# A change to a kernel

A Trainium2 kernel in raw Bass for eight cores. Each change is traced through the code before it is run; then its result is given, and at the end why.

## The inputs

The reference program's inputs, by name, type and shape, before any split over the cores:

~~~text
dense_ctx: float32 [512, 16]
ids: int32 [512, 64]
tbl_0: float32 [12500, 16]
tbl_1: float32 [1000, 16]
tbl_2: float32 [1000, 16]
tbl_3: float32 [125000, 16]
tbl_4: float32 [12500, 16]
tbl_5: float32 [1250, 16]
tbl_6: float32 [12500, 16]
tbl_7: float32 [125000, 16]
tbl_8: float32 [1000, 16]
tbl_9: float32 [1250, 16]
tbl_10: float32 [125000, 16]
tbl_11: float32 [12500, 16]
tbl_12: float32 [1250, 16]
tbl_13: float32 [125000, 16]
tbl_14: float32 [1250, 16]
tbl_15: float32 [1000, 16]
tbl_16: float32 [1250, 16]
tbl_17: float32 [1250, 16]
tbl_18: float32 [12500, 16]
tbl_19: float32 [1000, 16]
tbl_20: float32 [12500, 16]
tbl_21: float32 [12500, 16]
tbl_22: float32 [12500, 16]
tbl_23: float32 [125000, 16]
tbl_24: float32 [1250, 16]
tbl_25: float32 [12500, 16]
tbl_26: float32 [125000, 16]
tbl_27: float32 [1000, 16]
tbl_28: float32 [1250, 16]
tbl_29: float32 [1000, 16]
tbl_30: float32 [125000, 16]
tbl_31: float32 [1250, 16]
tbl_32: float32 [125000, 16]
tbl_33: float32 [12500, 16]
tbl_34: float32 [125000, 16]
tbl_35: float32 [1000, 16]
tbl_36: float32 [1250, 16]
tbl_37: float32 [1000, 16]
tbl_38: float32 [12500, 16]
tbl_39: float32 [12500, 16]
tbl_40: float32 [1250, 16]
tbl_41: float32 [125000, 16]
tbl_42: float32 [125000, 16]
tbl_43: float32 [12500, 16]
tbl_44: float32 [1250, 16]
tbl_45: float32 [1000, 16]
tbl_46: float32 [12500, 16]
tbl_47: float32 [125000, 16]
tbl_48: float32 [12500, 16]
tbl_49: float32 [1000, 16]
tbl_50: float32 [125000, 16]
tbl_51: float32 [12500, 16]
tbl_52: float32 [12500, 16]
tbl_53: float32 [1000, 16]
tbl_54: float32 [12500, 16]
tbl_55: float32 [1250, 16]
tbl_56: float32 [1000, 16]
tbl_57: float32 [1000, 16]
tbl_58: float32 [1000, 16]
tbl_59: float32 [1250, 16]
tbl_60: float32 [12500, 16]
tbl_61: float32 [1250, 16]
tbl_62: float32 [1250, 16]
tbl_63: float32 [1000, 16]
W_top1: float32 [400, 512]
b_top1: float32 [512]
W_top2: float32 [512, 256]
b_top2: float32 [256]
W_top3: float32 [256, 1]
L0_rec_W0: float32 [4096, 128]
L0_rec_W1: float32 [8192, 128]
L0_rec_W2: float32 [8192, 128]
~~~

## The kernel

This version passes the check below. Parts that the changes do not touch are left out, as marked.

~~~python
from contextlib import ExitStack
import numpy as np
import concourse.bass as bass
from concourse import mybir
ALU = mybir.AluOpType
ACT = mybir.ActivationFunctionType
AX = mybir.AxisListType
F32 = mybir.dt.float32
F32R = mybir.dt.float32r
I32 = mybir.dt.int32
CORES = 8
P = 128
B = 512
S = B // CORES
F = 64
D = 16
N = 128
TS = P // D
TILES = S // TS
H1, H2 = 512, 256
BLOCK = 32
GROUPS = [[0], [1], [2, 3], [4, 5], [6, 7]]
NG = len(GROUPS)
GROUP_OF = {t: g for g, tiles in enumerate(GROUPS) for t in tiles}
WIDE = max(len(tiles) for tiles in GROUPS) * P
WIDTH = [len(tiles) * P for tiles in GROUPS]
LOOKUPS = [len(tiles) * TS // 2 for tiles in GROUPS]
LOOKUP0 = [sum(LOOKUPS[:g]) for g in range(NG)]
TURN = 4
NT0 = BLOCK // 2 + 1
WARMUP = 7
TURN_LEAD = 2
TURNED = [1, 2, 3, 4, 8, 12, 16]
ZBUFS = 9
ZHBUFS = 4
SPLIT = [
# ... lines 37 to 42 left out
POOL_PRODUCTS = [[] for _ in GROUPS]
SPLITS = [(g, n) for g in range(NG) for n in SPLIT[g]]
SPLIT_INDEX = {gn: e for e, gn in enumerate(SPLITS)}
Z_INDEX = {}
# ... lines 47 to 49 left out
POOL_Z = [sum(len(POOL_PRODUCTS[h]) for h in range(g)) for g in range(NG + 1)]
DVE_Z = [g * NT0 - POOL_Z[g] for g in range(NG + 1)]
QUAD = 4
QUADS = F // QUAD
SLOTS = TILES * QUADS
YBANKS = 5
TMPS = 4
ROLES = [
# ... lines 58 to 66 left out
ROLE = "".join(ROLES)
FIRST_D = [t * QUADS + ROLES[t].index("D") for t in range(TILES)]
ADD_LAG = 3
CHUNKS = 8
CH = F // CHUNKS
AHEAD = 3
WHOLE_QUADS = 11
EARLY = -1
HIGH_AT = [-1, -1, -1, -1, -1, 0, 7, 9]
LOW_AT = [-1, -1, 0, 3, 1, 6, 9, 11]
HIGH_ORDER = sorted(range(CHUNKS), key=lambda c: HIGH_AT[c])
LOW_ORDER = sorted(range(CHUNKS), key=lambda c: LOW_AT[c])
HIGH0_AFTER = 3
BASE1_AT = 0
PRODUCTS0_AFTER = 7
W0_SUM1_AFTER = 6
def spread(g, head, tail):
    first, last = GROUPS[g - 1][0] * QUADS + head, (GROUPS[g - 1][-1] + 1) * QUADS - tail
    return [first + j * (last - first) // (STEPS - 1) for j in range(STEPS)]
LO_LAG, L0_LAG = 2, 5
STEPS = NT0 + L0_LAG
HEAD = [None, 5, 1, 5, 0]
TAIL = [None, 5, 5, 5, 5]
STEP_SLOT = [None] + [spread(g, HEAD[g], TAIL[g]) for g in range(1, NG)]
POOL_LEAD = 2
POOL_PRODUCTS_AT = {}
# ... lines 93 to 96 left out
HALVES = 5
HALVES_SLOT = [None] + [GROUPS[g][0] * QUADS - HALVES for g in range(1, NG)]
XT_AT = [None, 4, 1, 5, 0]
XT_SLOT = [None] + [GROUPS[g - 1][0] * QUADS + XT_AT[g] for g in range(1, NG)]
FOLD_SLOTS = [7, 8, 9, 10]
H1_SLOT = 11
G_SLOT = 13
BD_SLOT = 12
SH = S // 2
LIN1_BEFORE = 1
H1_BEFORE = 0
L2_FROM = 126
L2_STEP = 5
COLS = P // SH
LOOKUP_FROM = {2: 0, 3: 12, 4: 30}
LOOKUP_SLOT = {}
# ... lines 113 to 115 left out
EARLY_LOOKUPS = [(g, k) for g in range(NG) if g not in LOOKUP_FROM for k in range(LOOKUPS[g])]
def acc_ops():
    ops = [(k, 0, k) for k in range(SLOTS) if ROLE[k] == "D"]
    ops += [(v_slot(k), 1, k) for k in range(SLOTS) if ROLE[k] == "V"]
    return [k for _, _, k in sorted(ops)]
def v_slot(k):
    return min(k + ADD_LAG, (k // QUADS + 1) * QUADS - 1)
ACC_INDEX = {k: e for e, k in enumerate(acc_ops())}
ACT_QUADS = [k for k in range(SLOTS) if ROLE[k] != "D"]
ACT_INDEX = {k: e for e, k in enumerate(ACT_QUADS)}
SECOND = [t * QUADS + ROLES[t].index("P") for t in range(TILES)]
POOL_QUADS = [k for k in range(SLOTS) if ROLE[k] == "P" and k not in SECOND]
CHAIN = {k: sum(m // QUADS == k // QUADS and m < k for m in POOL_QUADS) % 2 for k in POOL_QUADS}
CHAIN_INDEX = {k: sum(m < k and CHAIN[m] == CHAIN[k] for m in POOL_QUADS) for k in POOL_QUADS}
TMP_QUADS = [k for k in range(SLOTS) if ROLE[k] in "PV" and k not in SECOND]
TMP_INDEX = {k: e for e, k in enumerate(TMP_QUADS)}
CHUNKS_AT = {}
# ... lines 133 to 136 left out
W2_SLOT, W2_STEP = 34, 3
def accs_by(t):
    return sum(k < t * QUADS for k in ACC_INDEX)
def adds_by(t, chain):
    return sum(k < t * QUADS and CHAIN[k] == chain for k in POOL_QUADS)
def acts_by(t):
    return sum(k < t * QUADS for k in ACT_QUADS)
def tower(nc, tables, ids, mask, mask2, eye, eye2, eye4, w0a, w0b, w1, w2, dense, wt1, wt1d, bt1, wt2, bt2, wt3, y):
    with ExitStack() as ctx:
        def sb(name, shape, dt=F32):
            return ctx.enter_context(nc.sbuf_tensor(name, shape, dt))
        def psum(name, shape):
            return ctx.enter_context(nc.psum_tensor(name, shape, F32))
        def sem(name):
            return ctx.enter_context(nc.semaphore(name))
# ... lines 152 to 154 left out
        ident = sb("ident", [P, P])
# ... lines 156 to 158 left out
        mask_sb = sb("mask_sb", [P, TS])
        half_mask = sb("half_mask", [P, TS // 2])
# ... lines 161 to 164 left out
        w0 = sb("w0", [P, NT0, N])
# ... lines 166 to 170 left out
        gbuf = sb("gbuf", [P, F, S])
# ... lines 172 to 186 left out
        h1_lo = sb("h1_lo", [P, 2, N], F32R)
# ... lines 188 to 198 left out
        small = psum("small", [P, 512])
        ids_in = sem("ids_in")
        idx_ready = sem("idx_ready")
        lookups_issued = sem("lookups_issued")
        warmup_ready = sem("warmup_ready")
        ones_ready = sem("ones_ready")
        looked_up = [sem(f"looked_up{g}") for g in range(NG)]
        consts_in = sem("consts_in")
        w0_in = [sem("w0_in0"), sem("w0_in1")]
        w0_sum0, w0_sum1 = sem("w0_sum0"), sem("w0_sum1")
        w0_hi_ready = sem("w0_hi_ready")
        w0_lo_ready = sem("w0_lo_ready")
        w1_in = [sem(f"w1_in{c}") for c in range(CHUNKS)]
# ... lines 212 to 221 left out
        z_pool = sem("z_pool")
# ... lines 223 to 233 left out
        h1_hi_ready = sem("h1_hi_ready")
        h1_lo_ready = sem("h1_lo_ready")
        y_ready = sem("y_ready")
        act_quad = sem("act_quad")
        acc_half = sem("acc_half")
        pool_add = [sem("pool_add0"), sem("pool_add1")]
        fold = sem("fold")
        bd_ready = sem("bd_ready")
        g_ready = sem("g_ready")
        g_taken = sem("g_taken")
        l2_ready = sem("l2_ready")
        h2part_ready = sem("h2part_ready")
        h2turned = sem("h2turned")
        h2sum_ready = sem("h2sum_ready")
        lin1 = sem("lin1")
        hid1_act = sem("hid1_act")
# ... lines 250 to 256 left out
        w0b_sb = gbuf[:].rearrange("p i s -> p (i s)")[:, 0:(NT0 - 2) * N].rearrange("p (t n) -> p t n", n=N)
# ... lines 258 to 262 left out
            ((0, 1024, H2), (1024, 1152, P), (1152, 1408, S), (1408, 1536, P), (1536, 1792, N)))
        wt3_sb, hid2 = wt3_sb[:, 0, :], hid2[:, 0, :]
        bt2_sb = z_flat[0:1, 1792:1792 + H2]
        W0_PARTS = [(1, 6), (6, NT0 - 1)]
        l0acc, xt = l0bank[:, 0:WIDE], l0bank[:, WIDE:]
        g_halves = [gx[:, 0:TS // 2 * F], small[:, 512 - TS // 2 * F:]]
        l2_out = [l0bank[:, 0:N], gx[:, 0:N]]
        h2_out, lin2_out, y_out_bank = yq[:, YBANKS - 1, 0:S], small[:, 0:P], gx[0:1, 0:S]
# ... lines 271 to 273 left out
        TOP_LOADED = 16 * len(top_loads)
        block = ctx.enter_context(nc.Block())
        def raw_cols(g, rows):
            k = LOOKUP0[g]
            return raw[rows, k:k + LOOKUPS[g], :].rearrange("p k d -> p (k d)")
        def base_pieces(g):
            half, buf = WIDTH[g] // 2, g % 2
            pieces = []
            for h in range(2):
                cols, r0 = slice(h * half, (h + 1) * half), h * F
                pieces += [(xa[0:F, buf, cols], raw_cols(g, slice(r0, r0 + F))),
                           (xb[0:F, buf, cols], raw_cols(g, slice(r0, r0 + F))),
                           (xa[F:P, buf, cols], raw_cols(g, slice(r0, r0 + F))),
                           (xb[F:F + BLOCK, buf, cols], raw_cols(g, slice(r0 + BLOCK, r0 + F))),
                           (xb[F + BLOCK:P, buf, cols], raw_cols(g, slice(r0, r0 + BLOCK)))]
            return pieces
        def wait_product(engine, g, n):
            if n in POOL_PRODUCTS[g]:
                engine.wait_ge(z_pool, Z_INDEX[g, n] + 1)
            else:
                engine.wait_ge(z_ready, Z_INDEX[g, n] + 1)
        def make_product(engine, nc_engine, g, n, done):
            a, b = (0, TURN) if n == NT0 - 1 else (n // TURN, n % TURN)
            cols, zi = slice(0, WIDTH[g]), g * NT0 + n
            if n > 0 or g > 0:
                engine.wait_ge(turned, g * len(TURNED) + sum(m <= n for m in TURNED))
            if zi >= ZBUFS:
                engine.wait_ge(z_used, zi - ZBUFS + 1)
            in_a = xa_turned[:, a - 1, cols] if a else xa[:, g % 2, cols]
            in_b = xb_turned[:, b - 1, cols] if b else xb[:, g % 2, cols]
            nc_engine.tensor_tensor(z[:, zi % ZBUFS, cols], in_a, in_b, ALU.mult).then_inc(done, 1)
        def wait_base(engine, g):
            if g == 0:
                engine.wait_ge(base_act, 5)
                engine.wait_ge(base_dve, 5)
            elif g == 1:
                engine.wait_ge(base1_act, 10)
            else:
                engine.wait_ge(base_in[g], 16 * 10)
        def every_other_pair(ap, odd):
            return ap.rearrange("p (a b m) n -> p a b (m n)", b=2, m=2)[:, :, odd, :]
        def quads(sl):
            return sl.rearrange("p (m n) -> p m n", n=N)
        @block.sync
        def _(sp):
            sp.dma_start(ids_sb[:], ids).then_inc(ids_in, 16)
            for part, (a, b) in enumerate(W0_PARTS):
                first, last = (0 if part == 0 else a), (b if part == 0 else NT0)
                sp.dma_start(w0[:, first:last, :], w0a[:, first:last, :]).then_inc(w0_in[part], 16)
                sp.dma_start(w0b_sb[:, a - 1:b - 1, :], w0b[:, a - 1:b - 1, :]).then_inc(w0_in[part], 16)
            sp.dma_start(ident[:], eye).then_inc(consts_in, 16)
            sp.dma_start(mask_sb[:], mask).then_inc(consts_in, 16)
            sp.dma_start(half_mask[:], mask2).then_inc(consts_in, 16)
            sp.wait_ge(lookups_issued, 1)
            for c in range(CHUNKS):
                if c >= AHEAD:
                    sp.wait_ge(w1_in[c - AHEAD], 16)
                sp.dma_start(stage[c], w1[:, c * CH:(c + 1) * CH, :]).then_inc(w1_in[c], 16)
            def bring_base(g):
                sp.wait_ge(looked_up[g], 16 * LOOKUPS[g])
                sp.wait_ge(z_ready, DVE_Z[g - 1])
                if POOL_Z[g - 1] > 0:
                    sp.wait_ge(z_pool, POOL_Z[g - 1])
                sp.wait_ge(xt_ready, g - 1)
                for out, in_ in base_pieces(g):
                    sp.dma_start(out, in_).then_inc(base_in[g], 16)
            bring_base(2)
            sp.wait_ge(y_ready, WHOLE_QUADS)
            sp.wait_ge(w1_hi_ready, CHUNKS)
            sp.wait_ge(w1_lo_ready, len(LOW_ORDER))
            bring_base(3)
            for e, c in enumerate(range(0, F, CH)):
                sp.wait_ge(y_ready, W2_SLOT + e * W2_STEP)
                for odd in range(2):
                    sp.dma_start(every_other_pair(w2_sb[:, c:c + CH, :], odd), every_other_pair(w2[:, c:c + CH, :], odd)).then_inc(w2_in, 16)
            bring_base(4)
            sp.wait_ge(z_used, NG * NT0)
            for out, in_ in top_loads:
                sp.dma_start(out, in_).then_inc(top_in, 16)
            sp.wait_ge(y_in_sbuf, 1)
            sp.dma_start(y, y_sb[:]).then_inc(y_out, 16)
            sp.wait_ge(y_out, 16)
        @block.gpsimd
        def _(pool):
            def lookup(g, k):
                col = LOOKUP0[g] + k
                nc.gpsimd.indirect_dma_start(out=raw[:, col, :], out_offset=None, in_=tables,
                                             in_offset=bass.IndirectOffsetOnAxis(ap=idx[:, col:col + 1], axis=0)
                                             ).then_inc(looked_up[g], 16)
            def block_diagonal(t):
                g = GROUP_OF[t]
                pool.wait_ge(xs_ready, g + 1)
                pool.wait_ge(xs_hi_ready, g + 1)
                if t == GROUPS[g][0]:
                    tiles = slice(t, t + len(GROUPS[g]))
                    nc.gpsimd.tensor_tensor(xs_lo[:, tiles, :], xs[:, tiles, :], xs_hi[:, tiles, :].bitcast(F32),
                                            ALU.subtract).then_inc(xs_lo_ready, 1)
                if t >= 2:
                    pool.wait_ge(g_ready, t - 1)
                pool.wait_ge(xs_lo_ready, g + 1)
                for out, in_ in ((bd_hi, xs_hi), (bd_lo, xs_lo)):
                    nc.gpsimd.tensor_tensor(out[:, t % 2], in_[:, t:t + 1, :].bitcast(F32).to_broadcast([P, TS // 2, F]),
                                            half_mask[:].unsqueeze(2).to_broadcast([P, TS // 2, F]), ALU.mult).then_inc(bd_ready, 1)
            def add(k):
                t = k // QUADS
                chain = CHAIN[k]
                pool.wait_ge(act_quad, ACT_INDEX[k] + 1)
                if CHAIN_INDEX[k] > 0:
                    pool.wait_ge(pool_add[chain], 16 * CHAIN_INDEX[k])
                nc.gpsimd.dma_start(acc_p[:, t % 2, chain, :], tmp[:, TMP_INDEX[k] % TMPS, :], accum_op=ALU.add
                                    ).then_inc(pool_add[chain], 16)
            def w0_sum_second():
                a, b = W0_PARTS[1]
                pool.wait_ge(w0_in[1], 32)
                nc.gpsimd.tensor_tensor(w0[:, a:b, :], w0[:, a:b, :], w0b_sb[:, a - 1:b - 1, :], ALU.add).then_inc(w0_sum1, 1)
            pool.wait_ge(ids_in, 16)
            nc.gpsimd.tensor_tensor(idx[:], ids_sb[:, 0:S // 2], ids_sb[:, S // 2:].to_broadcast([P, S // 2]), ALU.add).then_inc(idx_ready, 1)
            pool.wait_ge(idx_ready, 1)
            for n, (g, k) in enumerate(EARLY_LOOKUPS):
                if n == LOOKUPS[0]:
                    nc.gpsimd.memset(y_sb[:], 0.0).then_inc(lookups_issued, 1)
                if n == W0_SUM1_AFTER:
                    w0_sum_second()
                if n == PRODUCTS0_AFTER:
                    for m in POOL_PRODUCTS[0]:
                        if m == POOL_PRODUCTS[0][0]:
                            wait_base(pool, 0)
                        make_product(pool, nc.gpsimd, 0, m, z_pool)
                lookup(g, k)
            pool.wait_ge(consts_in, 16 * 3)
            for s in range(SLOTS):
                if s % QUADS == BD_SLOT:
                    block_diagonal(s // QUADS)
                for g, n in POOL_PRODUCTS_AT.get(s, ()):
                    if n == POOL_PRODUCTS[g][0]:
                        wait_base(pool, g)
                    make_product(pool, nc.gpsimd, g, n, z_pool)
                for g, k in LOOKUP_SLOT.get(s, ()):
                    lookup(g, k)
                if s in CHAIN:
                    add(s)
            for g in range(NG):
                pool.wait_ge(looked_up[g], 16 * LOOKUPS[g])
        @block.scalar
        def _(act):
            def copy(out, in_, done):
                nc.scalar.activation(out, in_, ACT.Copy).then_inc(done, 1)
            def w1_high(c):
                act.wait_ge(w1_in[c], 16)
                copy(w1_hi[:, c * CH * N:(c + 1) * CH * N], stage[c].rearrange("p i n -> p (i n)"), w1_hi_ready)
            def high(g):
                act.wait_ge(z_used, (g + 1) * NT0)
                if g >= 2:
                    act.wait_ge(y_ready, (GROUPS[g - 2][-1] + 1) * QUADS)
                copy(h0_hi[:, g % 2, 0:WIDTH[g]], l0acc[:, 0:WIDTH[g]], h0_hi_ready)
            def x_out(g):
                act.wait_ge(xt_ready, g + 1)
                n = len(GROUPS[g])
                tiles, x = slice(GROUPS[g][0], GROUPS[g][0] + n), xt[:, 0:n * F].rearrange("p (t i) -> p t i", i=F)
                copy(xs[:, tiles, :], x, xs_ready)
                act.wait_ge(xs_ready, g + 1)
                copy(xs_hi[:, tiles, :], xs[:, tiles, :], xs_hi_ready)
            def z_high(g, n):
                i = SPLIT_INDEX[g, n]
                wait_product(act, g, n)
                if i >= ZHBUFS:
                    act.wait_ge(z_used, SPLITS[i - ZHBUFS][0] * NT0 + SPLITS[i - ZHBUFS][1] + 1)
                copy(z_hi[:, i % ZHBUFS, 0:WIDTH[g]], z[:, (g * NT0 + n) % ZBUFS, 0:WIDTH[g]], z_hi_ready)
            def scale(k):
                t, q = k // QUADS, k % QUADS
                if ROLE[k] == "F" or k == SECOND[t]:
                    act.wait_ge(xs_ready, GROUP_OF[t] + 1)
                    if t >= 2:
                        act.wait_ge(fold, 4 * (t - 2) + 2)
                    out = acc_p[:, t % 2, 0 if ROLE[k] == "F" else 1, :]
                else:
                    m = TMP_INDEX[k]
                    if m >= TMPS:
                        before = TMP_QUADS[m - TMPS]
                        if ROLE[before] == "P":
                            act.wait_ge(pool_add[CHAIN[before]], 16 * (CHAIN_INDEX[before] + 1))
                        else:
                            act.wait_ge(acc_half, 2 * ACC_INDEX[before] + 2)
                    out = tmp[:, m % TMPS, :]
                act.wait_ge(y_ready, k + 1)
                for m in range(QUAD):
                    i = q * QUAD + m
                    ins = nc.scalar.activation(out[:, m * N:(m + 1) * N], yq[:, k % YBANKS, m * N:(m + 1) * N], ACT.Copy,
                                               scale=xs[:, t, i:i + 1])
                ins.then_inc(act_quad, 1)
            def g_out(t):
                act.wait_ge(g_ready, t + 1)
                for half in range(2):
                    s0 = t * TS + half * TS // 2
                    copy(gbuf[:, :, s0:s0 + TS // 2].rearrange("p i s -> p s i"), g_halves[half].rearrange("p (s i) -> p s i", i=F),
                         g_taken)
            def h1_high(t):
                act.wait_ge(fold, 4 * t + 4)
                if t >= 2:
                    act.wait_ge(g_ready, t - 1)
                copy(h1_hi[:, t % 2, :], h1[:, t % 2, :], h1_hi_ready)
            act.wait_ge(looked_up[0], 16 * LOOKUPS[0])
            for out, in_ in base_pieces(0)[1::2]:
                copy(out, in_, base_act)
            x_out(0)
            for e, c in enumerate(HIGH_ORDER):
                if e == HIGH0_AFTER:
                    act.wait_ge(z_used, NT0)
                    copy(h0_whole[:], l0acc[:, 0:P], h0_whole_ready)
                    high(0)
                if HIGH_AT[c] == EARLY:
                    w1_high(c)
            for s in range(SLOTS):
# ... lines 487 to 490 left out
                if s == BASE1_AT:
                    act.wait_ge(looked_up[1], 16 * LOOKUPS[1])
                    for out, in_ in base_pieces(1):
                        copy(out, in_, base1_act)
                if s == W0_HI_SLOT:
                    act.wait_ge(w0_sum0, 1)
                    act.wait_ge(w0_sum1, 1)
                    copy(w0_hi[:], w0[:], w0_hi_ready)
                if ROLE[s] != "D":
                    scale(s)
# ... lines 501 to 512 left out
            h1_high(TILES - 1)
            act.wait_ge(l2_ready, 1)
            copy(h2part[:, 0, :], l2_out[0], h2part_ready)
            act.wait_ge(g_ready, TILES)
            copy(h1sum[:], small[:, 0:S], h2sum_ready)
            g_out(TILES - 1)
            act.wait_ge(l2_ready, 2)
            copy(h2part[:, 1, :], l2_out[1], h2part_ready)
            act.wait_ge(top_in, TOP_LOADED)
            for m in range(0, H1 // P, 2):
                act.wait_ge(lin1, m + 1)
                nc.scalar.activation(hid1[:, m, :], yq[:, m, 0:S], ACT.Relu, bias=bt1_sb[:, m:m + 1]).then_inc(hid1_act, 1)
        @block.vector
        def _(dve):
            def w0_sum_first():
                a, b = W0_PARTS[0]
                dve.wait_ge(w0_in[0], 32)
                nc.vector.tensor_tensor(w0[:, a:b, :], w0[:, a:b, :], w0b_sb[:, a - 1:b - 1, :], ALU.add).then_inc(w0_sum0, 1)
            def w1_low(c):
                cols = slice(c * CH * N, (c + 1) * CH * N)
                dve.wait_ge(w1_hi_ready, HIGH_ORDER.index(c) + 1)
                nc.vector.tensor_tensor(w1_lo[:, cols], stage[c].rearrange("p i n -> p (i n)"), w1_hi[:, cols].bitcast(F32),
                                        ALU.subtract).then_inc(w1_lo_ready, 1)
            def turn(g, n):
                cols = slice(0, WIDTH[g])
                if n < TURN:
                    out, in_, by = xb_turned[:, n - 1, cols], xb[:, g % 2, cols], n
                elif n == NT0 - 1:
                    out, in_, by = xb_turned[:, TURN - 1, cols], xb[:, g % 2, cols], n
                else:
                    out, in_, by = xa_turned[:, n // TURN - 1, cols], xa[:, g % 2, cols], -n
                nc.vector.stream_shuffle(out, in_, [(u + by) % BLOCK for u in range(BLOCK)]).then_inc(turned, 1)
            def product(g, n):
                if n == 0:
                    wait_base(dve, g)
                    if g >= 1 and POOL_Z[g] > 0:
                        dve.wait_ge(z_pool, POOL_Z[g])
                    for first in range(1, TURN_LEAD):
                        turn(g, first)
                if n not in POOL_PRODUCTS[g]:
                    make_product(dve, nc.vector, g, n, z_ready)
                if n + TURN_LEAD in TURNED:
                    turn(g, n + TURN_LEAD)
            def z_low(g, n):
                i, cols = SPLIT_INDEX[g, n], slice(0, WIDTH[g])
                dve.wait_ge(z_hi_ready, i + 1)
                nc.vector.tensor_tensor(z_lo[:, i % ZHBUFS, cols], z[:, (g * NT0 + n) % ZBUFS, cols],
                                        z_hi[:, i % ZHBUFS, cols].bitcast(F32), ALU.subtract).then_inc(z_lo_ready, 1)
            def low(g):
                cols = slice(0, WIDTH[g])
                dve.wait_ge(h0_hi_ready, g + 1)
                nc.vector.tensor_tensor(h0_lo[:, g % 2, cols], l0acc[:, cols], h0_hi[:, g % 2, cols].bitcast(F32),
                                        ALU.subtract).then_inc(h0_lo_ready, 1)
                first = GROUPS[g][0] * TS
                nc.vector.tensor_reduce(h0sum[:, first:first + WIDTH[g] // D], l0acc[:, cols].rearrange("p (s d) -> p s d", d=D),
                                        AX.X, ALU.add).then_inc(h0_summed, 1)
            def h1_low(t):
                dve.wait_ge(h1_hi_ready, t + 1)
                nc.vector.tensor_tensor(h1_lo[:, t % 2, :], h1[:, t % 2, :], h1_hi[:, t % 2, :].bitcast(F32),
                                        ALU.subtract).then_inc(h1_lo_ready, 1)
            def accumulate(k):
                t, q = k // QUADS, k % QUADS
                e, acc = ACC_INDEX[k], acc_d[:, t % 2, :]
                dve.wait_ge(y_ready, k + 1)
                if k == FIRST_D[t]:
                    dve.wait_ge(xs_ready, GROUP_OF[t] + 1)
                    if t >= 2:
                        dve.wait_ge(fold, 4 * (t - 1))
                    nc.vector.tensor_tensor(quads(acc), quads(yq[:, k % YBANKS, :]),
                                            xs[:, t, q * QUAD:(q + 1) * QUAD].unsqueeze(2).to_broadcast([P, QUAD, N]),
                                            ALU.mult).then_inc(acc_half, 2)
                    return
                for m in range(QUAD):
                    i, cols = q * QUAD + m, slice(m * N, (m + 1) * N)
                    if m % 2 == 0:
                        dve.wait_ge(acc_half, 2 * e - 1 + m // 2)
                    ins = nc.vector.scalar_tensor_tensor(out=acc[:, cols], in0=yq[:, k % YBANKS, cols], scalar=xs[:, t, i:i + 1],
                                                         in1=acc[:, cols], op0=ALU.mult, op1=ALU.add)
                    if m % 2 == 1:
                        ins.then_inc(acc_half, 1)
            def add(k):
                e, acc = ACC_INDEX[k], acc_d[:, (k // QUADS) % 2, :]
                dve.wait_ge(act_quad, ACT_INDEX[k] + 1)
                dve.wait_ge(acc_half, 2 * e)
                nc.vector.tensor_tensor(acc, acc, tmp[:, TMP_INDEX[k] % TMPS, :], ALU.add).then_inc(acc_half, 2)
            def fold_step(t, step):
                acc = acc_d[:, t % 2, :]
                if step < 2:
                    if step == 0:
                        dve.wait_ge(acc_half, 2 * accs_by(t + 1))
                        dve.wait_ge(act_quad, acts_by(t + 1))
                    else:
                        dve.wait_ge(fold, 4 * t + 1)
                    dve.wait_ge(pool_add[step], 16 * adds_by(t + 1, step))
                    nc.vector.tensor_tensor(acc, acc, acc_p[:, t % 2, step, :], ALU.add).then_inc(fold, 1)
                elif step == 2:
                    dve.wait_ge(fold, 4 * t + 2)
                    nc.vector.tensor_tensor(acc[:, 0:2 * N], acc[:, 0:2 * N], acc[:, 2 * N:4 * N], ALU.add).then_inc(fold, 1)
                else:
                    dve.wait_ge(fold, 4 * t + 3)
                    if t >= 2:
                        dve.wait_ge(g_ready, t - 1)
                    nc.vector.tensor_tensor(h1[:, t % 2, :], acc[:, 0:N], acc[:, N:2 * N], ALU.add).then_inc(fold, 1)
            nc.vector.memset(acc_d[:, 0, :], 0.0).then_inc(warmup_ready, 1)
            nc.vector.memset(ones[:], 1.0).then_inc(ones_ready, 1)
            w0_sum_first()
            dve.wait_ge(looked_up[0], 16 * LOOKUPS[0])
            for out, in_ in base_pieces(0)[0::2]:
                nc.vector.tensor_copy(out, in_).then_inc(base_dve, 1)
            for n in range(NT0):
                product(0, n)
            for c in LOW_ORDER:
                if LOW_AT[c] == EARLY:
                    w1_low(c)
            low(0)
            for s in range(SLOTS):
# ... lines 629 to 632 left out
                if s == W0_LO_SLOT:
                    dve.wait_ge(w0_hi_ready, 1)
                    nc.vector.tensor_tensor(w0_lo[:], w0[:], w0_hi[:].bitcast(F32), ALU.subtract).then_inc(w0_lo_ready, 1)
                if ROLE[s] == "D":
                    accumulate(s)
                for k in range(t * QUADS, s + 1):
                    if ROLE[k] == "V" and v_slot(k) == s:
                        add(k)
                if t >= 1 and q in FOLD_SLOTS:
                    fold_step(t - 1, FOLD_SLOTS.index(q))
                if t >= 1 and q == H1_SLOT + 1:
                    h1_low(t - 1)
                for g in range(1, NG):
                    for j in range(STEPS):
# ... lines 647 to 649 left out
                            z_low(g, j - LO_LAG)
                    if s == HALVES_SLOT[g]:
                        low(g)
            for step in range(4):
                fold_step(TILES - 1, step)
            h1_low(TILES - 1)
            dve.wait_ge(h2turned, 1)
            nc.vector.tensor_copy(h2sum[:], h2_out).then_inc(h2sum_ready, 1)
            dve.wait_ge(top_in, TOP_LOADED)
            for m in range(1, H1 // P, 2):
                dve.wait_ge(lin1, m + 1)
                nc.vector.tensor_scalar(hid1[:, m, :], yq[:, m, 0:S], bt1_sb[:, m:m + 1], 0.0, ALU.add, ALU.max).then_inc(hid1_dve, 1)
            dve.wait_ge(lin2, 1)
            nc.vector.scalar_tensor_tensor(out=hid2, in0=lin2_out, scalar=0.0, in1=wt3_sb, op0=ALU.max, op1=ALU.mult,
                                           accum_out=y_half[:]).then_inc(y_half_ready, 1)
            dve.wait_ge(lin3, 1)
            nc.vector.tensor_copy(y_sb[:], y_out_bank).then_inc(y_in_sbuf, 1)
        @block.tensor
        def _(pe):
            def turn_x(g):
                if g == 1:
                    pe.wait_ge(base1_act, 10)
                elif g > 1:
                    pe.wait_ge(base_in[g], 16 * 10)
                if g > 0:
                    pe.wait_ge(h0_lo_ready, g)
                    pe.wait_ge(h0_summed, g)
                for j in range(len(GROUPS[g])):
                    ins = nc.tensor.transpose(xt[:, j * F:(j + 1) * F], xa[0:F, g % 2, j * P:(j + 1) * P], ident[0:F, 0:F])
                ins.then_inc(xt_ready, 1)
            def contract(g, n):
                zi, out = g * NT0 + n, l0acc[:, 0:WIDTH[g]]
                if n == 0:
                    pe.wait_ge(xs_ready, g + 1)
                first, last = n == 0, n == NT0 - 1
                if n in SPLIT[g]:
                    i = SPLIT_INDEX[g, n]
                    pe.wait_ge(z_lo_ready, i + 1)
                    if i == 0:
                        pe.wait_ge(w0_lo_ready, 1)
                    hi, lo = z_hi[:, i % ZHBUFS, 0:WIDTH[g]], z_lo[:, i % ZHBUFS, 0:WIDTH[g]]
                    nc.tensor.matmul(out, w0_hi[:, n, :], hi, start=first, stop=False)
                    nc.tensor.matmul(out, w0_lo[:, n, :], hi, start=False, stop=False)
                    nc.tensor.matmul(out, w0_hi[:, n, :], lo, start=False, stop=last).then_inc(z_used, 1)
                else:
                    wait_product(pe, g, n)
                    nc.tensor.matmul(out, w0[:, n, :], z[:, zi % ZBUFS, 0:WIDTH[g]], start=first, stop=last).then_inc(z_used, 1)
            def bank_free(k):
                if ROLE[k] == "D":
                    pe.wait_ge(acc_half, 2 * ACC_INDEX[k] + 2)
                else:
                    pe.wait_ge(act_quad, ACT_INDEX[k] + 1)
            def l2_free():
                pe.wait_ge(h0_summed, NG)
                pe.wait_ge(xs_ready, NG)
                pe.wait_ge(w2_in, 32 * CHUNKS)
                pe.wait_ge(g_taken, TILES)
            def quad(k):
                t, q = k // QUADS, k % QUADS
# ... lines 709 to 728 left out
                nc.tensor.matmul(bank, h0_lo[:, g % 2, lhs], w1_hi[:, rhs], start=False, stop=True).then_inc(y_ready, 1)
            def layer2(half, i):
                rows = slice(i % COLS * SH, (i % COLS + 1) * SH)
                ins = nc.tensor.matmul(l2_out[half][rows, :], gbuf[:, i, half * SH:(half + 1) * SH], w2_sb[:, i, :],
                                       start=(i < COLS), stop=(i >= F - COLS))
                if i == F - 1:
                    ins.then_inc(l2_ready, 1)
            def h2_turn(half):
                pe.wait_ge(h2part_ready, half + 1)
                ins = nc.tensor.matmul(h2_out[:, half * SH:(half + 1) * SH], h2part[:, half, :], ident4[:], start=True, stop=True)
                if half == 1:
                    ins.then_inc(h2turned, 1)
            def lin1_h1(m):
                nc.tensor.matmul(yq[:, m, 0:S], wt1_sb[:, 1, m * P:(m + 1) * P], h1sum[:], start=False, stop=False)
            def g_product(t):
                pe.wait_ge(h1_lo_ready, t + 1)
                pe.wait_ge(bd_ready, 2 * (t + 1))
                if t >= 1:
                    pe.wait_ge(g_taken, 2 * t)
                terms = ((h1_hi, bd_hi), (h1_hi, bd_lo), (h1_lo, bd_hi))
                for e, (left, right) in enumerate(terms):
                    for half in range(2):
                        rows = slice(half * P // 2, (half + 1) * P // 2)
                        nc.tensor.matmul(g_halves[half], left[rows, t % 2, :], right[rows, t % 2].rearrange("p s i -> p (s i)"),
                                         start=(e == 0), stop=(e == len(terms) - 1))
                nc.tensor.matmul(small[:, t * TS:(t + 1) * TS], h1[:, t % 2, :], mask_sb[:], start=True, stop=True).then_inc(g_ready, 1)
            pe.wait_ge(warmup_ready, 1)
            for _ in range(WARMUP):
                nc.tensor.matmul(yq[:, 0, :], acc_d[:, 0, 0:P], acc_d[:, 0, :], start=True, stop=True)
            pe.wait_ge(consts_in, 16 * 3)
            pe.wait_ge(base_act, 5)
            pe.wait_ge(base_dve, 5)
            turn_x(0)
            pe.wait_ge(w0_sum0, 1)
            for n in range(NT0):
                if n == W0_PARTS[1][0]:
                    pe.wait_ge(w0_sum1, 1)
                contract(0, n)
            for s in range(SLOTS):
                t, q = s // QUADS, s % QUADS
                quad(s)
# ... lines 770 to 782 left out
                l2_free()
            for i in L2_LATE:
                layer2(0, i)
            pe.wait_ge(top_in, TOP_LOADED)
            pe.wait_ge(h0_summed, NG)
            all_m = range(H1 // P)
            for m in all_m:
                if m == LIN1_BEFORE:
                    g_product(TILES - 1)
                bank_free(SLOTS - 1 - (SLOTS - 1 - m) % YBANKS)
                cols = slice(m * P, (m + 1) * P)
                nc.tensor.matmul(yq[:, m, 0:S], wt1_sb[:, 0, cols], h0sum[:], start=True, stop=False)
                nc.tensor.matmul(yq[:, m, 0:S], wt1d_sb[:, cols], dense_t[:], start=False, stop=False)
            pe.wait_ge(h2sum_ready, 1)
            h2_bank = YBANKS - 1
            bank_free(SLOTS - 1 - (SLOTS - 1 - h2_bank) % YBANKS)
            h2_turn(0)
            for m in range(H1_BEFORE):
                lin1_h1(m)
            pe.wait_ge(g_taken, 2 * TILES)
            for i in range(F):
                layer2(1, i)
            pe.wait_ge(ones_ready, 1)
            for half in range(H2 // P):
                nc.tensor.matmul(lin2_out[half * S:(half + 1) * S, :], ones[:], bt2_sb[:, half * P:(half + 1) * P],
                                 start=True, stop=False)
            for m in range(H1_BEFORE, H1 // P):
                lin1_h1(m)
            h2_turn(1)
            pe.wait_ge(h2sum_ready, 2)
            for m in all_m:
                nc.tensor.matmul(yq[:, m, 0:S], wt1_sb[:, 2, m * P:(m + 1) * P], h2sum[:], start=False, stop=True).then_inc(lin1, 1)
            for n in all_m:
# ... lines 816 to 825 left out
def kernel(**inputs):
# ... lines 827 to 832 left out
    part, tile = np.arange(P)[:, None], np.arange(NT0)[None, :]
# ... lines 834 to 836 left out
    first = BLOCK * np.array([0, 1, 0, 1])[quadrant] + (row - by_a) % BLOCK
    second = BLOCK * np.array([0, 1, 1, 0])[quadrant] + (row + by_b) % BLOCK
    w0 = a["L0_rec_W0"]
    def by_rows(w, rows):
        return np.ascontiguousarray(w.reshape(-1, rows, w.shape[-1]).transpose(1, 0, 2))
    mask = (np.arange(P)[:, None] // D == np.arange(TS)).astype(np.float32)
# ... lines 843 to 855 left out
    for core in range(CORES):
        rows = slice(core * S, (core + 1) * S)
        ids, lookups, s0 = a["ids"][rows], [], 0
# ... lines 859 to 865 left out
    args = [nc.dram_tensor(n, x.shape, mybir.dt.from_np(x.dtype), kind="ExternalInput").ap() for n, x in maps[0].items()]
    args.append(nc.dram_tensor("y_dram", (1, S), F32, kind="ExternalOutput").ap())
# ... lines 868 to 871 left out
~~~

## The check

Each version is built for the chip and then run in the instruction-level simulator with its race detector on. The run must end, and the outputs must be finite and agree with the reference within bounds. A version can fail by a data race, a semaphore race, a deadlock, NaN or inf, wrong values, a read of memory that it has not written, or a refusal by the build. The simulator fills memory that was never written with NaN and refuses most reads of bytes that still belong to an earlier tile. The race detector takes semaphore waits and drains, with what follows from them, as order. Queue order serves between TensorE's matmuls and transposes, except in the row-tile case below; on another engine it does not order a compute instruction's write after an earlier compute instruction's read, whatever the distance. It also counts as data races, when nothing orders them, two engines on one PSUM bank and 32-partition quadrant, reads included; two matmuls from different row tiles of one tiling mode into one bank and quadrant; and two Pool instructions in which different Q7 cores both read or both write the same 16 partitions, the cores being counted from each operand's start partition. A wait on an engine's compute instruction covers its earlier compute instructions. Most reads of SBUF or PSUM bytes last written under another tensor's name are refused, padding included.

## Change 1, to the kernel above

~~~diff
--- before.py
+++ after.py
@@ -28,7 +28,7 @@
 LOOKUP0 = [sum(LOOKUPS[:g]) for g in range(NG)]
 TURN = 4
 NT0 = BLOCK // 2 + 1
-WARMUP = 7
+WARMUP = 9
 TURN_LEAD = 2
 TURNED = [1, 2, 3, 4, 8, 12, 16]
 ZBUFS = 9
@@ -72,14 +72,13 @@
 AHEAD = 3
 WHOLE_QUADS = 11
 EARLY = -1
-HIGH_AT = [-1, -1, -1, -1, -1, 0, 7, 9]
-LOW_AT = [-1, -1, 0, 3, 1, 6, 9, 11]
+HIGH_AT = [-1, 0, 1, 3, 4, 6, 8, 9]
+LOW_AT = [1, 3, 13, 15, 17, 7, 9, 11]
 HIGH_ORDER = sorted(range(CHUNKS), key=lambda c: HIGH_AT[c])
 LOW_ORDER = sorted(range(CHUNKS), key=lambda c: LOW_AT[c])
-HIGH0_AFTER = 3
+HIGH0_AFTER = 1
 BASE1_AT = 0
-PRODUCTS0_AFTER = 7
-W0_SUM1_AFTER = 6
+W0_SUM_AT = 8
 def spread(g, head, tail):
     first, last = GROUPS[g - 1][0] * QUADS + head, (GROUPS[g - 1][-1] + 1) * QUADS - tail
     return [first + j * (last - first) // (STEPS - 1) for j in range(STEPS)]
@@ -103,8 +102,8 @@
 G_SLOT = 13
 BD_SLOT = 12
 SH = S // 2
-LIN1_BEFORE = 1
-H1_BEFORE = 0
+LIN1_BEFORE = 2
+EARLY_FOLD = SLOTS - 2
 L2_FROM = 126
 L2_STEP = 5
 COLS = P // SH
@@ -119,7 +118,8 @@
     ops += [(v_slot(k), 1, k) for k in range(SLOTS) if ROLE[k] == "V"]
     return [k for _, _, k in sorted(ops)]
 def v_slot(k):
-    return min(k + ADD_LAG, (k // QUADS + 1) * QUADS - 1)
+    t = k // QUADS
+    return min(k + (ADD_LAG if t < TILES - 1 else 1), (t + 1) * QUADS - 1)
 ACC_INDEX = {k: e for e, k in enumerate(acc_ops())}
 ACT_QUADS = [k for k in range(SLOTS) if ROLE[k] != "D"]
 ACT_INDEX = {k: e for e, k in enumerate(ACT_QUADS)}
@@ -203,9 +203,10 @@
         warmup_ready = sem("warmup_ready")
         ones_ready = sem("ones_ready")
         looked_up = [sem(f"looked_up{g}") for g in range(NG)]
-        consts_in = sem("consts_in")
-        w0_in = [sem("w0_in0"), sem("w0_in1")]
-        w0_sum0, w0_sum1 = sem("w0_sum0"), sem("w0_sum1")
+        ident_in = sem("ident_in")
+        masks_in = sem("masks_in")
+        w0_in = [sem("w0_in0"), sem("w0_in1"), sem("w0_in2")]
+        w0_sum = [sem("w0_sum0"), sem("w0_sum1"), sem("w0_sum2")]
         w0_hi_ready = sem("w0_hi_ready")
         w0_lo_ready = sem("w0_lo_ready")
         w1_in = [sem(f"w1_in{c}") for c in range(CHUNKS)]
@@ -241,6 +242,7 @@
         bd_ready = sem("bd_ready")
         g_ready = sem("g_ready")
         g_taken = sem("g_taken")
+        g_taken_last = sem("g_taken_last")
         l2_ready = sem("l2_ready")
         h2part_ready = sem("h2part_ready")
         h2turned = sem("h2turned")
@@ -263,7 +265,7 @@
             ((0, 1024, H2), (1024, 1152, P), (1152, 1408, S), (1408, 1536, P), (1536, 1792, N)))
         wt3_sb, hid2 = wt3_sb[:, 0, :], hid2[:, 0, :]
         bt2_sb = z_flat[0:1, 1792:1792 + H2]
-        W0_PARTS = [(1, 6), (6, NT0 - 1)]
+        W0_PARTS = [(1, 6), (6, 11), (11, NT0 - 1)]
         l0acc, xt = l0bank[:, 0:WIDE], l0bank[:, WIDE:]
         g_halves = [gx[:, 0:TS // 2 * F], small[:, 512 - TS // 2 * F:]]
         l2_out = [l0bank[:, 0:N], gx[:, 0:N]]
@@ -318,17 +320,20 @@
         def _(sp):
             sp.dma_start(ids_sb[:], ids).then_inc(ids_in, 16)
             for part, (a, b) in enumerate(W0_PARTS):
-                first, last = (0 if part == 0 else a), (b if part == 0 else NT0)
+                if part == 2:
+                    sp.wait_ge(lookups_issued, 1)
+                first, last = (0 if part == 0 else a), (NT0 if b == NT0 - 1 else b)
                 sp.dma_start(w0[:, first:last, :], w0a[:, first:last, :]).then_inc(w0_in[part], 16)
                 sp.dma_start(w0b_sb[:, a - 1:b - 1, :], w0b[:, a - 1:b - 1, :]).then_inc(w0_in[part], 16)
-            sp.dma_start(ident[:], eye).then_inc(consts_in, 16)
-            sp.dma_start(mask_sb[:], mask).then_inc(consts_in, 16)
-            sp.dma_start(half_mask[:], mask2).then_inc(consts_in, 16)
-            sp.wait_ge(lookups_issued, 1)
+                if part == 0:
+                    sp.dma_start(ident[:], eye).then_inc(ident_in, 16)
             for c in range(CHUNKS):
                 if c >= AHEAD:
                     sp.wait_ge(w1_in[c - AHEAD], 16)
                 sp.dma_start(stage[c], w1[:, c * CH:(c + 1) * CH, :]).then_inc(w1_in[c], 16)
+                if c == 0:
+                    sp.dma_start(mask_sb[:], mask).then_inc(masks_in, 16)
+                    sp.dma_start(half_mask[:], mask2).then_inc(masks_in, 16)
             def bring_base(g):
                 sp.wait_ge(looked_up[g], 16 * LOOKUPS[g])
                 sp.wait_ge(z_ready, DVE_Z[g - 1])
@@ -382,25 +387,14 @@
                     pool.wait_ge(pool_add[chain], 16 * CHAIN_INDEX[k])
                 nc.gpsimd.dma_start(acc_p[:, t % 2, chain, :], tmp[:, TMP_INDEX[k] % TMPS, :], accum_op=ALU.add
                                     ).then_inc(pool_add[chain], 16)
-            def w0_sum_second():
-                a, b = W0_PARTS[1]
-                pool.wait_ge(w0_in[1], 32)
-                nc.gpsimd.tensor_tensor(w0[:, a:b, :], w0[:, a:b, :], w0b_sb[:, a - 1:b - 1, :], ALU.add).then_inc(w0_sum1, 1)
             pool.wait_ge(ids_in, 16)
             nc.gpsimd.tensor_tensor(idx[:], ids_sb[:, 0:S // 2], ids_sb[:, S // 2:].to_broadcast([P, S // 2]), ALU.add).then_inc(idx_ready, 1)
             pool.wait_ge(idx_ready, 1)
             for n, (g, k) in enumerate(EARLY_LOOKUPS):
                 if n == LOOKUPS[0]:
                     nc.gpsimd.memset(y_sb[:], 0.0).then_inc(lookups_issued, 1)
-                if n == W0_SUM1_AFTER:
-                    w0_sum_second()
-                if n == PRODUCTS0_AFTER:
-                    for m in POOL_PRODUCTS[0]:
-                        if m == POOL_PRODUCTS[0][0]:
-                            wait_base(pool, 0)
-                        make_product(pool, nc.gpsimd, 0, m, z_pool)
                 lookup(g, k)
-            pool.wait_ge(consts_in, 16 * 3)
+            pool.wait_ge(masks_in, 16 * 2)
             for s in range(SLOTS):
                 if s % QUADS == BD_SLOT:
                     block_diagonal(s // QUADS)
@@ -463,7 +457,7 @@
                 ins.then_inc(act_quad, 1)
             def g_out(t):
                 act.wait_ge(g_ready, t + 1)
-                for half in range(2):
+                for half in range(2 if t < TILES - 1 else 1):
                     s0 = t * TS + half * TS // 2
                     copy(gbuf[:, :, s0:s0 + TS // 2].rearrange("p i s -> p s i"), g_halves[half].rearrange("p (s i) -> p s i", i=F),
                          g_taken)
@@ -493,8 +487,8 @@
                     for out, in_ in base_pieces(1):
                         copy(out, in_, base1_act)
                 if s == W0_HI_SLOT:
-                    act.wait_ge(w0_sum0, 1)
-                    act.wait_ge(w0_sum1, 1)
+                    for part in range(len(W0_PARTS)):
+                        act.wait_ge(w0_sum[part], 1)
                     copy(w0_hi[:], w0[:], w0_hi_ready)
                 if ROLE[s] != "D":
                     scale(s)
@@ -513,9 +507,9 @@
             h1_high(TILES - 1)
             act.wait_ge(l2_ready, 1)
             copy(h2part[:, 0, :], l2_out[0], h2part_ready)
-            act.wait_ge(g_ready, TILES)
+            g_out(TILES - 1)
+            act.wait_ge(g_taken_last, 1)
             copy(h1sum[:], small[:, 0:S], h2sum_ready)
-            g_out(TILES - 1)
             act.wait_ge(l2_ready, 2)
             copy(h2part[:, 1, :], l2_out[1], h2part_ready)
             act.wait_ge(top_in, TOP_LOADED)
@@ -524,10 +518,10 @@
                 nc.scalar.activation(hid1[:, m, :], yq[:, m, 0:S], ACT.Relu, bias=bt1_sb[:, m:m + 1]).then_inc(hid1_act, 1)
         @block.vector
         def _(dve):
-            def w0_sum_first():
-                a, b = W0_PARTS[0]
-                dve.wait_ge(w0_in[0], 32)
-                nc.vector.tensor_tensor(w0[:, a:b, :], w0[:, a:b, :], w0b_sb[:, a - 1:b - 1, :], ALU.add).then_inc(w0_sum0, 1)
+            def w0_add(part):
+                a, b = W0_PARTS[part]
+                dve.wait_ge(w0_in[part], 32)
+                nc.vector.tensor_tensor(w0[:, a:b, :], w0[:, a:b, :], w0b_sb[:, a - 1:b - 1, :], ALU.add).then_inc(w0_sum[part], 1)
             def w1_low(c):
                 cols = slice(c * CH * N, (c + 1) * CH * N)
                 dve.wait_ge(w1_hi_ready, HIGH_ORDER.index(c) + 1)
@@ -574,6 +568,8 @@
                 t, q = k // QUADS, k % QUADS
                 e, acc = ACC_INDEX[k], acc_d[:, t % 2, :]
                 dve.wait_ge(y_ready, k + 1)
+                if k == SLOTS - 1:
+                    dve.wait_ge(fold, 4 * t + 1)
                 if k == FIRST_D[t]:
                     dve.wait_ge(xs_ready, GROUP_OF[t] + 1)
                     if t >= 2:
@@ -598,11 +594,14 @@
             def fold_step(t, step):
                 acc = acc_d[:, t % 2, :]
                 if step < 2:
+                    last = t == TILES - 1
                     if step == 0:
-                        dve.wait_ge(acc_half, 2 * accs_by(t + 1))
+                        dve.wait_ge(acc_half, 2 * (accs_by(t + 1) - last))
                         dve.wait_ge(act_quad, acts_by(t + 1))
                     else:
                         dve.wait_ge(fold, 4 * t + 1)
+                        if last:
+                            dve.wait_ge(acc_half, 2 * accs_by(t + 1))
                     dve.wait_ge(pool_add[step], 16 * adds_by(t + 1, step))
                     nc.vector.tensor_tensor(acc, acc, acc_p[:, t % 2, step, :], ALU.add).then_inc(fold, 1)
                 elif step == 2:
@@ -615,11 +614,14 @@
                     nc.vector.tensor_tensor(h1[:, t % 2, :], acc[:, 0:N], acc[:, N:2 * N], ALU.add).then_inc(fold, 1)
             nc.vector.memset(acc_d[:, 0, :], 0.0).then_inc(warmup_ready, 1)
             nc.vector.memset(ones[:], 1.0).then_inc(ones_ready, 1)
-            w0_sum_first()
+            w0_add(0)
+            w0_add(1)
             dve.wait_ge(looked_up[0], 16 * LOOKUPS[0])
             for out, in_ in base_pieces(0)[0::2]:
                 nc.vector.tensor_copy(out, in_).then_inc(base_dve, 1)
             for n in range(NT0):
+                if n == W0_SUM_AT:
+                    w0_add(2)
                 product(0, n)
             for c in LOW_ORDER:
                 if LOW_AT[c] == EARLY:
@@ -640,6 +642,8 @@
                         add(k)
                 if t >= 1 and q in FOLD_SLOTS:
                     fold_step(t - 1, FOLD_SLOTS.index(q))
+                if s == EARLY_FOLD:
+                    fold_step(TILES - 1, 0)
                 if t >= 1 and q == H1_SLOT + 1:
                     h1_low(t - 1)
                 for g in range(1, NG):
@@ -650,9 +654,13 @@
                             z_low(g, j - LO_LAG)
                     if s == HALVES_SLOT[g]:
                         low(g)
-            for step in range(4):
+            for step in range(1, 4):
                 fold_step(TILES - 1, step)
             h1_low(TILES - 1)
+            dve.wait_ge(g_ready, TILES)
+            s0 = S - TS // 2
+            nc.vector.tensor_copy(gbuf[:, :, s0:S].rearrange("p i s -> p s i"), g_halves[1].rearrange("p (s i) -> p s i", i=F)
+                                  ).then_inc(g_taken_last, 1)
             dve.wait_ge(h2turned, 1)
             nc.vector.tensor_copy(h2sum[:], h2_out).then_inc(h2sum_ready, 1)
             dve.wait_ge(top_in, TOP_LOADED)
@@ -741,12 +749,14 @@
             def lin1_h1(m):
                 nc.tensor.matmul(yq[:, m, 0:S], wt1_sb[:, 1, m * P:(m + 1) * P], h1sum[:], start=False, stop=False)
             def g_product(t):
-                pe.wait_ge(h1_lo_ready, t + 1)
+                pe.wait_ge(h1_hi_ready, t + 1)
                 pe.wait_ge(bd_ready, 2 * (t + 1))
                 if t >= 1:
                     pe.wait_ge(g_taken, 2 * t)
                 terms = ((h1_hi, bd_hi), (h1_hi, bd_lo), (h1_lo, bd_hi))
                 for e, (left, right) in enumerate(terms):
+                    if left is h1_lo:
+                        pe.wait_ge(h1_lo_ready, t + 1)
                     for half in range(2):
                         rows = slice(half * P // 2, (half + 1) * P // 2)
                         nc.tensor.matmul(g_halves[half], left[rows, t % 2, :], right[rows, t % 2].rearrange("p s i -> p (s i)"),
@@ -755,14 +765,14 @@
             pe.wait_ge(warmup_ready, 1)
             for _ in range(WARMUP):
                 nc.tensor.matmul(yq[:, 0, :], acc_d[:, 0, 0:P], acc_d[:, 0, :], start=True, stop=True)
-            pe.wait_ge(consts_in, 16 * 3)
+            pe.wait_ge(ident_in, 16)
             pe.wait_ge(base_act, 5)
             pe.wait_ge(base_dve, 5)
             turn_x(0)
-            pe.wait_ge(w0_sum0, 1)
             for n in range(NT0):
-                if n == W0_PARTS[1][0]:
-                    pe.wait_ge(w0_sum1, 1)
+                for part, (a, b) in enumerate(W0_PARTS):
+                    if n == (0 if part == 0 else a):
+                        pe.wait_ge(w0_sum[part], 1)
                 contract(0, n)
             for s in range(SLOTS):
                 t, q = s // QUADS, s % QUADS
@@ -783,31 +793,33 @@
                 l2_free()
             for i in L2_LATE:
                 layer2(0, i)
+            g_product(TILES - 1)
             pe.wait_ge(top_in, TOP_LOADED)
             pe.wait_ge(h0_summed, NG)
             all_m = range(H1 // P)
-            for m in all_m:
-                if m == LIN1_BEFORE:
-                    g_product(TILES - 1)
+            def lin1_first(m):
                 bank_free(SLOTS - 1 - (SLOTS - 1 - m) % YBANKS)
                 cols = slice(m * P, (m + 1) * P)
                 nc.tensor.matmul(yq[:, m, 0:S], wt1_sb[:, 0, cols], h0sum[:], start=True, stop=False)
                 nc.tensor.matmul(yq[:, m, 0:S], wt1d_sb[:, cols], dense_t[:], start=False, stop=False)
-            pe.wait_ge(h2sum_ready, 1)
-            h2_bank = YBANKS - 1
-            bank_free(SLOTS - 1 - (SLOTS - 1 - h2_bank) % YBANKS)
-            h2_turn(0)
-            for m in range(H1_BEFORE):
-                lin1_h1(m)
-            pe.wait_ge(g_taken, 2 * TILES)
+            for m in range(LIN1_BEFORE):
+                lin1_first(m)
+            pe.wait_ge(g_taken, 2 * TILES - 1)
+            pe.wait_ge(g_taken_last, 1)
             for i in range(F):
                 layer2(1, i)
+            for m in range(LIN1_BEFORE, H1 // P):
+                lin1_first(m)
             pe.wait_ge(ones_ready, 1)
             for half in range(H2 // P):
                 nc.tensor.matmul(lin2_out[half * S:(half + 1) * S, :], ones[:], bt2_sb[:, half * P:(half + 1) * P],
                                  start=True, stop=False)
-            for m in range(H1_BEFORE, H1 // P):
+            pe.wait_ge(h2sum_ready, 1)
+            for m in all_m:
                 lin1_h1(m)
+            h2_bank = YBANKS - 1
+            bank_free(SLOTS - 1 - (SLOTS - 1 - h2_bank) % YBANKS)
+            h2_turn(0)
             h2_turn(1)
             pe.wait_ge(h2sum_ready, 2)
             for m in all_m:
~~~

### Trace

1. Diff, in order.
- Constants: `WARMUP`, `HIGH_AT`, `LOW_AT`, `HIGH0_AFTER` and `LIN1_BEFORE` change; `W0_SUM_AT` and `EARLY_FOLD = 126` arrive; `PRODUCTS0_AFTER`, `W0_SUM1_AFTER` and `H1_BEFORE` go.
- `v_slot`: lag 1 in the last tile.
- Semaphores: `consts_in` splits into `ident_in` and `masks_in`; there are three `w0_in` and three `w0_sum`; `g_taken_last` is new.
- Sync: three w0 parts, the third behind `lookups_issued`; mask loads move after w1 chunk 0.
- Pool: its w0 sum and its group 0 products go; it waits on `masks_in`.
- Scalar: the last `g_out` does one half; the `h1sum` copy now follows `g_taken_last`.
- Vector: three `w0_add`, an early fold of tile 7, and a copy of `g_halves[1]` into `gbuf`.
- Tensor: `g_product` waits for `h1_lo` late; the tail (`lin1_first`, layer 2, the `lin2_out` bias, `lin1_h1`, `h2_turn`) is reordered.

2. w0 parts. Is every tile of w0 loaded and summed before use? Loads of `w0a` cover 0:6, 6:11 and 11:17, since `NT0 if b == NT0 - 1` gives 17 for part 2. Sums cover 1:6, 6:11 and 11:16. The tensor engine waits for `w0_sum[0]` at n=0, `[1]` at n=6 and `[2]` at n=11. Tile 16 has no sum, but `dve.wait_ge(w0_in[part], 32)` covers both DMAs of part 2 before `w0_sum[2]`. Each wait takes the full total of 32, so partial DMA counts cannot meet it.

3. Could the third part deadlock? Sync waits for the Pool memset at n=4, which needs only `ids_in` and `idx_ready`. Vector reaches `w0_add(2)` before product 8, having made products 0 to 7; those need base pieces from lookups of group 0, issued before the memset. No cycle appears. `w0b_sb` lies in `gbuf`, whose first overwrite by `g_out(0)` waits for `g_ready`, which follows the tensor engine's wait on `w0_sum[2]`.

4. Masks. Tensor no longer waits for `mask_sb` itself. Its reader is the last matmul of `g_product`, after `pe.wait_ge(bd_ready, 2 * (t + 1))`; Pool raises `bd_ready` only after `pool.wait_ge(masks_in, 16 * 2)`, which is the full count. `half_mask` is read by Pool itself. `ident` is covered by `ident_in`. The removed Pool products loop ran over the group 0 list, printed as `[]`.

5. w1 chunks. `HIGH_ORDER` becomes 0..7; `LOW_ORDER` becomes 0, 1, 5, 6, 7, 2, 3, 4. First low: slot 1 needs high count 1, done before the slots. Middle: chunk 5 at slot 7 needs count 6, produced at Scalar's slot 6. Last: chunk 4 at slot 17 needs count 5, long met. Sync then waits for 8 lows before `bring_base(3)`, whose group begins at slot 64. The consumers in `quad` are partly left out, so their waits are not judged.

6. Early fold. At s=126, `fold_step(7, 0)` waits for `2 * (accs_by(8) - 1)`. This needs exactly one accumulation op at slot 127. The `ROLES` lines are left out; the added `k == SLOTS - 1` branch in `accumulate` fits a final "D". A "V" at 126 would block, and that cannot be settled from the print.
Given a final D: tile 6 has raised `fold` to 28, step 0 makes 29, and `accumulate(127)` waits for `4 * 7 + 1 = 29` before touching `acc`. Step 1 waits for 29 and for the whole `acc_half` total. Those are consistent.

7. `g_taken` counts. Tiles 0 to 6 give 14, the last gives 1, so 15 equals `2 * TILES - 1`. `g_product(7)` needs 14. The DVE copy writes `gbuf` columns 60:64 and Scalar writes 56:60, disjoint. `g_halves[1]` is `small[:, 256:512]` with [P, 4, 64] on both sides, and Vector may read PSUM.

8. Bank `small` in the tail, readers. Vector reads `small[:, 256:512]` after `g_ready` 8. Scalar's `copy(h1sum[:], small[:, 0:S], h2sum_ready)` comes after `act.wait_ge(g_taken_last, 1)`, so the two reads do not overlap. `g_out(7)` half 0 reads `gx`, a different bank.

9. Bank `small`, next writer. `lin2_out` is `small[:, 0:P]`, columns 0:128, which contains the 64 columns that `h1sum` is copied from. The tensor order after the change is:
- `lin1_first(0)` and `lin1_first(1)`;
- `pe.wait_ge(g_taken, 2 * TILES - 1)` and `pe.wait_ge(g_taken_last, 1)`;
- 64 `layer2(1, i)`;
- `lin1_first(2)` and `(3)`;
- `pe.wait_ge(ones_ready, 1)`;
- the two matmuls into `lin2_out` with `start=True`;
- only then `pe.wait_ge(h2sum_ready, 1)`.

Is the Scalar copy of `small[:, 0:S]` ordered before those two matmuls? Before the change, `pe.wait_ge(h2sum_ready, 1)` stood ahead of `h2_turn(0)` and so ahead of the bias matmuls. That wait is now below them.

10. Other edges are tried. `g_taken` at 15 is raised by `g_out(7)`, which Scalar issues before the `h1sum` copy, so it covers nothing later. `g_taken_last` is raised by Vector, and the Scalar copy itself waits on it: copy and tensor engine are released by the same event. `bank_free` in `lin1_first(2)` looks at quad 127 and in `(3)` at quad 123, both finished before the copy. `ones_ready` is from the start of the kernel. The late `top_in` wait precedes all this and follows `z_used`. Layer 2's own increments go to Scalar, not back. No semaphore connects the copy's end to the matmuls.

11. So Scalar reads `small[:, 0:64]` and the tensor engine writes `small[0:64, 0:128]` and `[64:128, 0:128]` with nothing between them. The 64 layer 2 matmuls probably leave the copy time to finish, but elapsed time is not a semaphore edge. It is both a same-bytes overwrite and a bank-and-quadrant pair; the Trainium skill's PSUM page says that two engines on one bank and quadrant must be kept apart by a semaphore, since the hardware does not arbitrate.

12. Remaining places. `g_product` reads `h1_hi` after `h1_hi_ready`, and `h1_lo` after its own wait placed before the third term. `h2_turn(0)` has `h2part_ready`. `h2sum_ready` 1 can only come from Scalar, since Vector's increment needs `h2turned`, raised after that wait. The tail shows no cycle.

13. Weighing: the unordered read and write of `small` rest wholly on printed lines and exist on every schedule under a detector that counts only waits and drains, with what follows from them. The unseen `ROLES` is a lesser doubt. The forecast is a data race between the `h1sum` copy and the `lin2_out` bias matmuls.

Verdict before the run: it fails with a data race (chance of passing: 4 in 100).

### Result

The version failed with a data race.

~~~text
PsumBankConflict: PSUM bank conflict (core 0): PE WRITE(small) and the earlier Activation READ(small) both use PSUM bank 7, partitions 0-31, and nothing orders them: the earlier instruction is Activation instruction #380 and engine PE is only synchronized with Activation instructions through #379.
Prior Instruction I-1084 : ACT Activation wait:S[g_taken_last]>=1 out=[dt.float32@h1sum_set:[[64, 128], [1, 64]]] in=[dt.float32@small_set:[[512, 128], [1, 64]], 0, 1, 0] func=ActivationFunctionType.Copy  update:S[h2sum_ready]++1
Current Instruction I-3006 :  PE Matmult wait:S[ones_ready]>=1 out=[dt.float32@small_set:[[512, 64], [1, 128]]] in=[dt.float32@z_set+1792:[[2304, 1], [1, 128]], dt.float32@ones_set:[[64, 1], [1, 64]]] start_tensor_calc=True stop_tensor_calc=False tile_size=(32, 64) tile_position=(0, 0) 
~~~

## Trying a fix

Steps 9 to 11 found this fault: PE I-3006 is a `lin2_out` bias matmul into `small`, and Activation I-1084 is the `h1sum` copy, #380, with PE ordered only through #379. The repair tried here puts `pe.wait_ge(h2sum_ready, 1)` ahead of both bias matmuls.

~~~diff
--- before.py
+++ after.py
@@ -812,8 +812,8 @@
                 lin1_first(m)
             pe.wait_ge(ones_ready, 1)
+            pe.wait_ge(h2sum_ready, 1)
             for half in range(H2 // P):
                 nc.tensor.matmul(lin2_out[half * S:(half + 1) * S, :], ones[:], bt2_sb[:, half * P:(half + 1) * P],
                                  start=True, stop=False)
-            pe.wait_ge(h2sum_ready, 1)
             for m in all_m:
                 lin1_h1(m)
~~~

The first `h2sum_ready` count is raised by the `h1sum` copy, so both bias matmuls now follow its read, and `lin1_h1` stays covered. The copy needs only `g_taken_last` and Scalar's earlier work, none of which depends on the moved wait, so no cycle arises. No count or buffer changes. The remaining risk is a second fault in the reordered tail or its left-out lines; the printed edges there look closed. Chance of passing: 88 in 100.

The patched version passed the check.

The run confirms that the race is gone and that the check finds no second fault in the reordered tail; the patched version was not run on a chip. The patch cures the fault: it orders the copy's read before the bias matmuls. It gives up only the chance that these two matmuls overlap the copy, which was the race itself. The wait could also stand directly before the `ones_ready` wait.

## Why change 1 failed

The rule comes from the message and the Trainium skill's PSUM page: two engines on one bank and quadrant need a semaphore, since the hardware does not arbitrate. Before the change, `pe.wait_ge(h2sum_ready, 1)` above `h2_turn(0)` gave that order. A chip is exposed too: an overlap raises `PSUM_COLLISION` and can spoil the read. Whether the matmuls in between always hide it was not run.

The trace in hindsight. The forecast was right, and by the real cause. Steps 9 to 11 decided it: the moved `h2sum_ready` wait, and the finding that neither `g_taken` at 15 nor `g_taken_last` covers the `h1sum` copy. Step 6 rested on the left-out `ROLES` lines and step 5 left the consumers in `quad` unjudged; the patched version, which keeps those parts, settles both for the simulator. The trace named no second fault, and the passing run shows none.

To carry over. When a change reorders the tail of one engine's queue, take each wait that moves down and list the reads and writes it used to precede. Before a PSUM bank is written again, find the wait or drain that covers its last reader: a wait on that reader's own count, on a later compute instruction or an explicit drain of its engine, or what follows from one of these. A count raised before that reader does not cover it.
